# A change to a kernel

A Trainium2 kernel in Tile for eight cores. Each change is traced through the code before it is run; then its result is given, and at the end why.

## The inputs

From the reference program:

~~~python
kernel_name = 'mk_adj_preln_d4_adj_r2_cc2d4e'
~~~

The reference program's inputs, by name, type and shape, before any split over the cores:

~~~text
x: bfloat16 [8, 1024, 128]
adj: bfloat16 [8, 1024, 1024]
L0_gnn_eps: bfloat16 [1]
L0_gnn_W1: bfloat16 [128, 256]
L0_gnn_b1: bfloat16 [256]
L0_gnn_W2: bfloat16 [256, 128]
L0_gnn_b2: bfloat16 [128]
L1_gnn_W: bfloat16 [128, 128]
L1_gnn_b: bfloat16 [128]
L2_gnn_W_q: bfloat16 [128, 128]
L2_gnn_W_k: bfloat16 [128, 128]
L2_gnn_W_v: bfloat16 [128, 128]
L2_gnn_W_e: bfloat16 [8, 1]
L2_gnn_W_o: bfloat16 [128, 128]
L3_gnn_W: bfloat16 [4, 128, 128]
L3_gnn_w1: bfloat16 [4, 128]
L3_gnn_b1: bfloat16 [4]
L3_gnn_w2: bfloat16 [4, 128]
L3_gnn_b2: bfloat16 [4]
L3_gnn_alpha: bfloat16 [4]
L3_gnn_bias: bfloat16 [4, 128]
~~~

## The kernel

This version passes the check below.

~~~python
import concourse.bass as bass
import concourse.tile as tile
from concourse import mybir
from concourse.masks import make_identity
from concourse.kernels.custom_comms.mesh import tile_mesh_allgather_device
F32 = mybir.dt.float32
BF = mybir.dt.bfloat16
ALU = mybir.AluOpType
ACT = mybir.ActivationFunctionType
AX = mybir.AxisListType
P = 128
NT = 8
N = 1024
D = 128
HW = 512
def input_shard_spec():
    core = ("core_a", "core_b", "hbm")
    return {"x": (core, None, None), "adj": (core, None, None)}
def kernel(tc, ins, outs):
    nc = tc.nc
    out = outs[0]
    from contextlib import ExitStack
    with ExitStack() as st:
        cp = st.enter_context(tc.tile_pool(name="const", bufs=1))
        wk = st.enter_context(tc.tile_pool(name="work", bufs=2))
        sm = st.enter_context(tc.tile_pool(name="small", bufs=4))
        ps = st.enter_context(tc.tile_pool(name="psum", bufs=1, space=bass.MemoryType.PSUM))
        ET_ = mybir.EngineType
        yb, every = body(tc, nc, ins, out, cp, wk, sm, ps, lambda: tc.manual_schedule(engines={ET_.PE, ET_.Activation, ET_.DVE}))
        gather(tc, nc, out, yb, every)
def body(tc, nc, ins, out, cp, wk, sm, ps, manual):
    V, S, G, T = nc.vector, nc.scalar, nc.gpsimd, nc.tensor
    def big(dt=F32, shape=None):
        return ps.tile(shape or [P, 1024], dt, name="S", tag="S", bufs=3)
    def small(dt=F32, shape=None, tag=None):
        return ps.tile(shape or [P, 512], dt, name="A", tag="A", bufs=2)
    idb = cp.tile([P, P], BF, name="idb")
    make_identity(nc, idb[:])
    ones = cp.tile([P, P], BF, name="ones")
    G.memset(ones[:], 1.0)
    epsc = cp.tile([P, 1], F32, name="epsc")
    V.memset(epsc[:], 1e-5)
    wrm = cp.tile([P, HW], BF, name="wrm")
    V.memset(wrm[:], 0.001)
    S.preload_act_table_set("natural_log_exp_and_others")
    xb = cp.tile([P, NT, D], BF, name="xb", tag="xb")
    xin = ins["x"][0].rearrange("(a p b) d -> p a b d", a=2, p=P, b=4)
    adj = ins["adj"][0].rearrange("(a p b) m -> a b p m", a=2, p=P, b=4)
    adjN = cp.tile([P, NT, N], BF, name="adjN", tag="adjN")
    W1 = cp.tile([P, 256], BF, name="W1")
    W2 = cp.tile([P, 2, D], BF, name="W2")
    L1W = cp.tile([P, D], BF, name="L1W")
    Wqkvo = cp.tile([P, 4, D], BF, name="Wqkvo")
    W3 = cp.tile([P, 4, D], BF, name="W3")
    sv = cp.tile([P, 23], BF, name="sv")
    b2 = cp.tile([P, D], BF, name="b2")
    l1b = cp.tile([P, D], BF, name="l1b")
    biasb = cp.tile([P, 512], BF, name="biasb")
    w12 = cp.tile([P, 2, 4], BF, name="w12")
    def ld(o, i):
        nc.sync.dma_start(out=o, in_=i)
    def lda(t):
        ld(adjN[:, t, :], adj[t // 4, t % 4])
    ld(xb[:].rearrange("p (a b) d -> p a b d", a=2), xin)
    lda(0)
    ld(sv[:, 0:1], ins["L0_gnn_eps"][:].partition_broadcast(P))
    lda(1)
    ld(sv[:, 1:3], ins["L0_gnn_b1"].rearrange("(k p) -> p k", p=P))
    lda(2)
    ld(b2[:], ins["L0_gnn_b2"][:].partition_broadcast(P))
    lda(3)
    ld(W1[:], ins["L0_gnn_W1"][:, :])
    lda(4)
    ld(W2[:], ins["L0_gnn_W2"].rearrange("(k p) d -> p k d", p=P))
    lda(5)
    lda(6)
    lda(7)
    ld(L1W[:], ins["L1_gnn_W"][:, :])
    for i, nm in enumerate(("q", "k", "v", "o")):
        ld(Wqkvo[:, i, :], ins["L2_gnn_W_" + nm][:, :])
    ld(l1b[:], ins["L1_gnn_b"][:].partition_broadcast(P))
    ld(sv[:, 3:11], ins["L2_gnn_W_e"].rearrange("h o -> (h o)").partition_broadcast(P))
    ld(sv[:, 11:15], ins["L3_gnn_alpha"][:].partition_broadcast(P))
    ld(sv[:, 15:19], ins["L3_gnn_b1"][:].partition_broadcast(P))
    ld(sv[:, 19:23], ins["L3_gnn_b2"][:].partition_broadcast(P))
    ld(W3[:], ins["L3_gnn_W"].rearrange("h f o -> f h o"))
    ld(w12[:, 0, :], ins["L3_gnn_w1"].rearrange("h o -> o h"))
    ld(w12[:, 1, :], ins["L3_gnn_w2"].rearrange("h o -> o h"))
    ld(biasb[:], ins["L3_gnn_bias"].rearrange("h o -> (h o)").partition_broadcast(P))
    xs = cp.tile([P, NT, D], F32, name="xs")
    def ln_bn(src, t0, nt):
        mv = sm.tile([P, NT, 2], F32, name="mv")
        bss = []
        for t in range(t0, t0 + nt):
            bs = sm.tile([P, 6], F32, name="bs", bufs=5)
            V.bn_stats(out=bs[:], in_=src[:, t, :])
            bss.append(bs)
        for k in range(nt):
            V.bn_aggr(out=mv[:, k, :], in_=bss[k][:])
        return mv
    def ln_rs(mv, nt):
        lnv = sm.tile([P, NT], F32, name="lnv")
        S.activation(lnv[:, :nt], mv[:, :nt, 1], ACT.Ln, bias=epsc[:])
        rs = sm.tile([P, NT], F32, name="rs")
        S.activation(rs[:, :nt], lnv[:, :nt], ACT.Exp, scale=-0.5)
        return rs
    def ln_nm(mv, rs, t0, nt, extra=None):
        if extra is not None:
            V.tensor_tensor(rs[:, :nt], rs[:, :nt], extra[:, t0:t0 + nt], op=ALU.mult)
        nm = sm.tile([P, NT], F32, name="nm")
        V.scalar_tensor_tensor(nm[:, :nt], mv[:, :nt, 0], -1.0, rs[:, :nt], op0=ALU.mult, op1=ALU.mult)
        return nm
    def ln_apply(dst, src, t0, nt, rs, nm, nact=2):
        ys = []
        for k in range(nt):
            t = t0 + k
            if k < nact:
                S.activation(dst[:, t, 0:D], src[:, t, :], ACT.Relu, bias=nm[:, k:k + 1], scale=rs[:, k:k + 1])
            else:
                y = sm.tile([P, D], F32, name="lny")
                V.tensor_scalar(y[:], src[:, t, :], rs[:, k:k + 1], nm[:, k:k + 1], op0=ALU.mult, op1=ALU.add)
                ys.append((t, y))
        for t, y in ys:
            V.tensor_scalar(dst[:, t, 0:D], y[:], 0.0, None, op0=ALU.max)
    h0 = cp.tile([P, NT, D], BF, name="h0", tag="hA")
    adjT = cp.tile([P, NT, N], BF, name="adjT")
    svf = cp.tile([P, 23], F32, name="svf")
    eps1, we, al = svf[:, 0:1], svf[:, 3:11], svf[:, 11:15]
    b1 = svf[:, 1:3]
    epsI = cp.tile([P, P], BF, name="epsI")
    weI = cp.tile([P, 8, P], BF, name="weI")
    wT = cp.tile([P, 5, D], BF, name="wT")
    o1 = cp.tile([P, 2, N], BF, name="o1", tag="zp")
    h1 = cp.tile([P, NT, D], BF, name="h1")
    h0T = cp.tile([P, N], BF, name="h0T", tag="h0T")
    deg = cp.tile([P, NT], F32, name="deg")
    dpos = cp.tile([P, NT], F32, name="dpos")
    dinv = cp.tile([P, NT], F32, name="dinv")
    amax = cp.tile([P, NT], BF, name="amax")
    G.tensor_copy(out=svf[:, 0:3], in_=sv[:, 0:3])
    G.tensor_tensor(xs[:], xb[:], b2[:].unsqueeze(1).to_broadcast([P, NT, D]), op=ALU.add)
    def colblk(a, t, b):
        return a[:, t, :].rearrange("p (a q b) -> p a b q", a=2, q=P, b=4)[:, b // 4, b % 4, :]
    def Tst(t):
        pt = small(BF, [P, NT, P])
        for b in range(NT):
            T.transpose(pt[:, b, :], colblk(adjN, t, b), idb[:])
        return pt
    def Tev(t, pt):
        if t % 2 == 0:
            S.copy(out=adjT[:, :, t * P:(t + 1) * P], in_=pt[:])
        else:
            V.tensor_copy(out=adjT[:, :, t * P:(t + 1) * P], in_=pt[:])
    pag = big()
    pdb = big(F32, [P, 2, 512])
    pcc = big(F32, [P, NT, D])
    def Ast(c):
        c0 = c * 256
        pa = pag[:, c0:c0 + 256]
        for m in range(NT):
            T.matmul(pa, lhsT=h0[:, m, :], rhs=adjT[:, m, c0:c0 + 256], start=(m == 0), stop=(m == NT - 1))
            if m < 2:
                T.matmul(pag[:, c0 + m * P:c0 + (m + 1) * P], lhsT=h0[:, 2 * c + m, :], rhs=epsI[:], start=False, stop=False, skip_group_check=True)
    def Aev(c):
        c0 = c * 256
        S.copy(out=h0T[:, c0:c0 + 256], in_=pag[:, c0:c0 + 256])
    def Dmm(c):
        for t in (2 * c, 2 * c + 1):
            for m in range(NT):
                T.matmul(pdb[:, 0, t:t + 1], lhsT=adjT[:, m, t * P:(t + 1) * P], rhs=ones[:, 0:1], start=(m == 0), stop=(m == NT - 1))
    def Dst():
        V.tensor_scalar(deg[:], pdb[:, 0, 0:NT], 1.0, None, op0=ALU.add)
        V.tensor_scalar(dpos[:], deg[:], 0.0, None, op0=ALU.is_gt)
        V.tensor_scalar(dinv[:], deg[:], 1e-18, None, op0=ALU.max)
        S.activation(dinv[:], dinv[:], ACT.Ln)
        S.activation(dinv[:], dinv[:], ACT.Exp, scale=-0.5)
    def Dfin():
        V.tensor_tensor(dinv[:], dinv[:], dpos[:], op=ALU.mult)
    def Bst(c):
        c0 = c * 256
        pa = pdb[:, 1, :].rearrange("p (k n) -> p k n", k=2)
        for k in range(2):
            T.matmul(pa[:, k, :], lhsT=W1[:, k * P:(k + 1) * P], rhs=h0T[:, c0:c0 + 256], start=True, stop=True)
        S.activation(o1[:, 0, c0:c0 + 256], pa[:, 0, :], ACT.Relu, bias=b1[:, 0:1])
        V.tensor_scalar(o1[:, 1, c0:c0 + 256], pa[:, 1, :], b1[:, 1:2], 0.0, op0=ALU.add, op1=ALU.max)
    def Cst(c):
        cs = slice(2 * c, 2 * c + 2)
        for t in (2 * c, 2 * c + 1):
            for k in range(2):
                T.matmul(pcc[:, t, :], lhsT=o1[:, k, t * P:(t + 1) * P], rhs=W2[:, k, :], start=(k == 0), stop=(k == 1))
        V.tensor_tensor(xs[:, cs, :], xs[:, cs, :], pcc[:, cs, :], op=ALU.add)
    def Mx(t):
        m1 = wk.tile([P, 512], BF, name="m1")
        V.tensor_tensor(m1[:], adjN[:, t, 0:512], adjN[:, t, 512:1024], op=ALU.max)
        m2 = wk.tile([P, 256], BF, name="m2")
        V.tensor_tensor(m2[:], m1[:, 0:256], m1[:, 256:512], op=ALU.max)
        V.reduce_max(amax[:, t:t + 1], m2[:], axis=AX.X)
    qkw = cp.tile([P, 2, 2, 4, 32], BF, name="qkw")
    G.memset(qkw[:], 0.0)
    wTr = wT[:].rearrange("p w (g h d) -> p w g h d", g=2, h=4)
    a1T = cp.tile([P, N], BF, name="a1T", tag="aggT")
    h2 = cp.tile([P, NT, D], BF, name="h2", tag="hA")
    h2T = cp.tile([P, N], BF, name="h2T")
    qk = cp.tile([P, 2, 2, N], BF, name="qk", tag="qk")
    vx = cp.tile([P, NT, 8, 17], BF, name="vx")
    maskT = cp.tile([P, NT, N], BF, name="maskT")
    def mask(j):
        V.tensor_scalar(maskT[:, j, :], adjT[:, j, :], 0.0, None, op0=ALU.not_equal)
    def warm(n, ps_):
        for _ in range(n):
            T.matmul(ps_, lhsT=wrm[:, 0:P], rhs=wrm[:], start=True, stop=True)
    def early():
        warm(8, pdb[:, 1, :])
        p0 = Tst(0)
        p1 = Tst(1)
        m0 = ln_bn(xb, 0, 4)
        s0 = ln_rs(m0, 4)
        m1 = ln_bn(xb, 4, 4)
        n0 = ln_nm(m0, s0, 0, 4)
        ln_apply(h0, xb, 0, 4, s0, n0)
        s1 = ln_rs(m1, 4)
        warm(2, pdb[:, 1, :])
        Tev(0, p0)
        n1 = ln_nm(m1, s1, 4, 4)
        Tev(1, p1)
        ln_apply(h0, xb, 4, 4, s1, n1)
        p2 = Tst(2)
        p3 = Tst(3)
        V.scalar_tensor_tensor(epsI[:], idb[:], eps1, idb[:], op0=ALU.mult, op1=ALU.add)
        Tev(2, p2)
        Tev(3, p3)
        Ast(0)
        p4 = Tst(4)
        Aev(0)
        p5 = Tst(5)
        Tev(4, p4)
        Bst(0)
        Tev(5, p5)
        Ast(1)
        Dmm(0)
        Aev(1)
        p6 = Tst(6)
        Cst(0)
        p7 = Tst(7)
        Bst(1)
        Tev(6, p6)
        Tev(7, p7)
        Ast(2)
        Dmm(1)
        Aev(2)
        Cst(1)
        Bst(2)
        Dmm(2)
        Ast(3)
        mA = ln_bn(xs, 0, 4)
        Aev(3)
        Dmm(3)
        Cst(2)
        Dst()
        Bst(3)
        sA = ln_rs(mA, 4)
        pw = small(BF, [P, NT, P])
        T.transpose(pw[:, 4, :], L1W[:], idb[:])
        for i in range(4):
            T.transpose(pw[:, i, :], Wqkvo[:, i, :], idb[:])
        Dfin()
        nA = ln_nm(mA, sA, 0, 4, dinv)
        Cst(3)
        ln_apply(h1, xs, 0, 4, sA, nA, 3)
        mB = ln_bn(xs, 4, 4)
        S.copy(out=wT[:], in_=pw[:, 0:5, :])
        sB = ln_rs(mB, 4)
        pa1 = big()
        def agg1(m):
            for nh in range(2):
                T.matmul(pa1[:, nh * HW:(nh + 1) * HW], lhsT=h1[:, m, :], rhs=adjT[:, m, nh * HW:(nh + 1) * HW], start=(m == 0), stop=(m == NT - 1))
            if m < 7:
                T.matmul(pa1[:, m * P:(m + 1) * P], lhsT=h1[:, m, :], rhs=idb[:], start=False, stop=False, skip_group_check=True)
            if m == 6:
                T.matmul(pa1[:, 7 * P:8 * P], lhsT=h1[:, 7, :], rhs=idb[:], start=False, stop=False, skip_group_check=True)
        for m in range(4):
            agg1(m)
        nB = ln_nm(mB, sB, 4, 4, dinv)
        ln_apply(h1, xs, 4, 4, sB, nB)
        for m in range(4, NT):
            agg1(m)
        V.tensor_scalar(qkw[:, 0, :, :, 0:16], wTr[:, 0], 0.25, None, op0=ALU.mult)
        V.tensor_copy(out=qkw[:, 1, :, :, 0:16], in_=wTr[:, 1])
        mask(0)
        mask(1)
        Mx(0)
        V.tensor_copy(out=a1T[:, 0:HW], in_=pa1[:, 0:HW])
        S.copy(out=a1T[:, HW:N], in_=pa1[:, HW:N])
        pl1 = big(F32, [P, NT, D])
        def W1st(hf):
            for t in range(hf * 4, hf * 4 + 4):
                T.matmul(pl1[:, t, :], lhsT=a1T[:, t * P:(t + 1) * P], rhs=wT[:, 4, :], start=True, stop=True)
        def l1t(hf):
            t0 = hf * 4
            tmp = wk.tile([P, 4, D], F32, name="l1tmp", bufs=1)
            for t in range(t0, t0 + 4):
                V.scalar_tensor_tensor(tmp[:, t - t0, :], pl1[:, t, :], dinv[:, t:t + 1], l1b[:], op0=ALU.mult, op1=ALU.add)
            return tmp
        def l1x(hf, tmp):
            hs = slice(hf * 4, hf * 4 + 4)
            V.scalar_tensor_tensor(xs[:, hs, :], tmp[:], 0.0, xs[:, hs, :], op0=ALU.max, op1=ALU.add)
        W1st(0)
        W1st(1)
        t0_ = l1t(0)
        l1x(0, t0_)
        mA = ln_bn(xs, 0, 4)
        sA = ln_rs(mA, 4)
        warm(6, pdb[:, 1, :])
        t1_ = l1t(1)
        nA = ln_nm(mA, sA, 0, 4)
        ln_apply(h2, xs, 0, 4, sA, nA, 4)
        l1x(1, t1_)
        mB = ln_bn(xs, 4, 4)
        transpose_rows(h2T, h2, 0, 4, act=True)
        sB = ln_rs(mB, 4)
        qkst(0, 0)
        nB = ln_nm(mB, sB, 4, 4)
        vst(0)
        ln_apply(h2, xs, 4, 4, sB, nB, 2)
    G.tensor_copy(out=svf[:, 3:23], in_=sv[:, 3:23])
    for h in range(8):
        G.tensor_scalar(weI[:, h, :], idb[:], we[:, h:h + 1], None, op0=ALU.mult)
    G.memset(vx[:, :, :, 16:17], 1.0)
    def transpose_rows(dst, src, t0, nt, act=False):
        pt = small(BF, [P, NT, P])
        for t in range(t0, t0 + nt):
            T.transpose(pt[:, t - t0, :], src[:, t, 0:D], idb[:])
        (S.copy if act else V.tensor_copy)(out=dst[:, t0 * P:(t0 + nt) * P], in_=pt[:, :nt, :].rearrange("p a b -> p (a b)"))
    def qkst(hf, g):
        sl = slice(hf * HW, (hf + 1) * HW)
        pa = big(F32, [P, 2, 512])
        for w in range(2):
            T.matmul(pa[:, w, :], lhsT=qkw[:, w, g].rearrange("p h d -> p (h d)"), rhs=h2T[:, sl], start=True, stop=True)
        if g == 0:
            V.tensor_copy(out=qk[:, g, 0, sl], in_=pa[:, 0])
            S.copy(out=qk[:, g, 1, sl], in_=pa[:, 1])
        else:
            S.copy(out=qk[:, g, :, sl], in_=pa[:])
    def vst(hf):
        pa = small(F32, [P, 4, 8, 16])
        for q in range(4):
            t = hf * 4 + q
            T.matmul(pa[:, q].rearrange("p h d -> p (h d)"), lhsT=h2T[:, t * P:(t + 1) * P], rhs=wT[:, 2, :], start=True, stop=True)
        V.tensor_copy(out=vx[:, hf * 4:hf * 4 + 4, :, 0:16], in_=pa[:])
    amd = cp.tile([P, NT, P], BF, name="amd", tag="zm")
    amB = cp.tile([P, N], BF, name="amB", tag="h0T")
    dfT = cp.tile([P, NT, N], BF, name="dfT", tag="adjN")
    MT = cp.tile([P, NT, N], BF, name="MT")
    ET = cp.tile([P, NT, N], BF, name="ET")
    W3T = cp.tile([P, 4, D], BF, name="W3T")
    ww1 = cp.tile([P, 4, P], BF, name="ww1")
    ww1f = cp.tile([P, 4], F32, name="ww1f")
    ww2 = cp.tile([P, 4], BF, name="ww2")
    w3s = cp.tile([P, 4, D], BF, name="w3s")
    w3a = cp.tile([P, 4, D], BF, name="w3a")
    oma = cp.tile([P, 4], F32, name="oma")
    i4 = cp.tile([P, 4, P], BF, name="i4")
    G.tensor_copy(out=i4[:], in_=idb[:].unsqueeze(1).to_broadcast([P, 4, P]))
    row0 = cp.tile([P, P], BF, name="row0")
    G.memset(row0[:], 0.0)
    G.memset(row0[0:1, :], 1.0)
    qI = cp.tile([P, P], BF, name="qI")
    bsum = cp.tile([P, 4], F32, name="bsum")
    h3 = cp.tile([P, NT, D + 1], BF, name="h3")
    G.memset(h3[:, :, D:D + 1], 1.0)
    h3T = cp.tile([P, N], BF, name="h3T")
    fts = cp.tile([P, NT, 4, D + 1], BF, name="fts")
    rB = cp.tile([P, 4, N], BF, name="rB")
    tj = cp.tile([P, NT, 4], F32, name="tj")
    vj = cp.tile([P, NT, 4], F32, name="vj")
    def w3prep1():
        pw = small(BF, [P, NT, P])
        for h in range(4):
            T.transpose(pw[:, h, :], W3[:, h, :], idb[:])
        V.tensor_copy(out=W3T[:], in_=pw[:, 0:4, :])
    def w3prep2():
        pf = small(F32, [P, 2, 4])
        for w in range(2):
            for h in range(4):
                T.matmul(pf[:, w, h:h + 1], lhsT=W3T[:, h, :], rhs=w12[:, w, h:h + 1], start=True, stop=True)
        V.tensor_copy(out=ww1f[:], in_=pf[:, 0, :])
        V.tensor_copy(out=ww2[:], in_=pf[:, 1, :])
        G.tensor_copy(out=ww1[:], in_=ww1f[:].unsqueeze(2).to_broadcast([P, 4, P]))
    def w3prep3():
        V.tensor_scalar(oma[:], al, -1.0, 1.0, op0=ALU.mult, op1=ALU.add)
        for h in range(4):
            V.tensor_scalar(w3s[:, h, :], W3[:, h, :], oma[:, h:h + 1], None, op0=ALU.mult)
    def w3prep4():
        for h in range(4):
            V.tensor_scalar(w3a[:, h, :], W3[:, h, :], al[:, h:h + 1], None, op0=ALU.mult)
        V.tensor_scalar(qI[:], idb[:], 0.25, None, op0=ALU.mult)
        V.tensor_tensor(bsum[:], svf[:, 15:19], svf[:, 19:23], op=ALU.add)
    def amx1():
        G.tensor_copy(out=amd[:], in_=amax[:].unsqueeze(2).to_broadcast([P, NT, P]))
    def amx2(hf):
        pm = small()
        for t in range(4):
            T.matmul(pm[:, t * P:(t + 1) * P], lhsT=amd[:, hf * 4 + t, :], rhs=idb[:], start=True, stop=True)
        V.tensor_copy(out=amB[:, hf * HW:(hf + 1) * HW], in_=pm[:])
    def dft(j):
        G.tensor_tensor(dfT[:, j, :], adjT[:, j, :], amB[:], op=ALU.subtract)
    def mtq(j):
        S.activation(MT[:, j, 0:HW], dfT[:, j, 0:HW], ACT.Exp, scale=1e9)
    fill = {}
    def at(step, f):
        fill.setdefault(step, []).append(f)
    at(0, lambda: transpose_rows(h2T, h2, 4, 4, act=True))
    at(0, lambda: (mask(2), mask(3)))
    at(1, lambda: qkst(1, 0))
    at(1, lambda: vst(1))
    at(2, lambda: (mask(4), mask(5)))
    at(3, lambda: qkst(0, 1))
    at(4, lambda: (mask(6), mask(7)))
    at(5, lambda: qkst(1, 1))
    for i in range(7):
        at(6 + i * 2, lambda t=1 + i: Mx(t))
    at(19, amx1)
    at(21, lambda: (amx2(0), amx2(1), [dft(j) for j in range(NT)]))
    at(7, w3prep1)
    at(9, w3prep2)
    at(11, w3prep3)
    at(13, w3prep4)
    for j in range(4):
        at(25 + j * 2, lambda j=j: mtq(j))
    def epilogue(ih, att):
        t0 = ih * 4
        last = ih == 1
        pt = small(BF, [P, 4, P])
        for q in range(4):
            T.transpose(pt[:, q, :], att[:, q, :], idb[:])
        aT = wk.tile([P, 4, P], BF, name="aT")
        V.tensor_copy(out=aT[:], in_=pt[:])
        yield
        po = small(F32, [P, 4, D])
        for q in range(4):
            T.matmul(po[:, q, :], lhsT=aT[:, q, :], rhs=wT[:, 3, :], start=True, stop=True)
        V.tensor_tensor(xs[:, t0:t0 + 4, :], xs[:, t0:t0 + 4, :], po[:], op=ALU.add)
        yield
        mv = ln_bn(xs, t0, 4)
        yield
        rs = ln_rs(mv, 4)
        nm = ln_nm(mv, rs, t0, 4)
        ln_apply(h3, xs, t0, 4, rs, nm, 2 if last else 0)
        yield
        transpose_rows(h3T, h3, t0, 4)
        G.tensor_scalar(xs[:, t0:t0 + 4, :], xs[:, t0:t0 + 4, :], -1.0, None, op0=ALU.add)
        yield
        pf2 = small(F32, [P, 4, 4])
        for q in range(4):
            t = t0 + q
            T.matmul(pf2[:, q, :], lhsT=h3T[:, t * P:(t + 1) * P], rhs=ww2[:], start=True, stop=True)
        S.activation(vj[:, t0:t0 + 4, :], pf2[:], ACT.Exp, scale=0.2)
        f2b = sm.tile([P, 4, 4], F32, name="f2b")
        V.tensor_tensor(f2b[:], pf2[:], bsum[:].unsqueeze(1).to_broadcast([P, 4, 4]), op=ALU.add)
        S.activation(tj[:, t0:t0 + 4, :], f2b[:], ACT.Exp, scale=0.8)
        V.tensor_copy(out=fts[:, t0:t0 + 4, :, D:D + 1], in_=vj[:, t0:t0 + 4, :].unsqueeze(3))
        yield
        for h in range(4):
            pp = small(F32, [P, 512])
            T.matmul(pp[:], lhsT=ww1[:, h, :], rhs=h3T[:, t0 * P:(t0 + 4) * P], start=True, stop=True)
            S.activation(rB[:, h, t0 * P:(t0 + 4) * P], pp[:], ACT.Exp, scale=0.8)
            yield
        for t in range(t0, t0 + 4):
            pp = small(F32, [P, 4, D])
            pf_ = pp[:].rearrange("p h d -> p (h d)")
            T.matmul(pf_, lhsT=h3T[:, t * P:(t + 1) * P], rhs=w3a[:].rearrange("p h d -> p (h d)"), start=True, stop=False)
            T.matmul(pf_, lhsT=row0[:], rhs=biasb[:], start=False, stop=True)
            V.tensor_tensor(fts[:, t, :, 0:D], pp[:], vj[:, t, :].unsqueeze(2).to_broadcast([P, 4, D]), op=ALU.mult)
            yield
    def unit_dve(ih, h, jp, name, tag, bufs, pool=False):
        isl = slice(ih * HW, (ih + 1) * HW)
        u = wk.tile([P, 2, 512], BF, name="u", tag="e", bufs=4)
        for k in range(2):
            V.tensor_scalar(u[:, k, :], rB[:, h, isl], tj[:, jp * 2 + k, h:h + 1], 1.0, op0=ALU.mult, op1=ALU.max)
        w = wk.tile([P, 2, 512], BF, name=name, tag=tag, bufs=bufs)
        (G if pool else V).tensor_tensor(w[:], u[:], MT[:, jp * 2:jp * 2 + 2, isl], op=ALU.mult)
        return w
    pre = {}
    def prework(h, jp):
        pre[h, jp] = unit_dve(0, h, jp, "wa", "wa", 8)
    with manual():
        early()
        pends = []
        epi = None
        cur = {}
        def flush_av():
            ih, g, j, ws = pends.pop(0)
            if j == 0:
                cur["pA"] = small(F32, [P, 4, 4, 17])
                if g == 0:
                    cur["att"] = wk.tile([P, 4, D], BF, name="att")
            pA, att = cur["pA"], cur["att"]
            for hh in range(4):
                for it in range(4):
                    T.matmul(pA[:, it, hh, :], lhsT=ws[hh // 2][:, hh % 2, it * P:(it + 1) * P], rhs=vx[:, j, g * 4 + hh, :], start=(j == 0 and hh == 0 and it == 0), stop=(j == NT - 1), skip_group_check=True)
            if j == NT - 1:
                rc = sm.tile([P, 4, 4, 1], F32, name="rc")
                V.reciprocal(rc[:], pA[:, :, :, 16:17])
                V.tensor_tensor(att[:, :, g * 64:(g + 1) * 64].rearrange("p a (h d) -> p a h d", h=4), pA[:, :, :, 0:16], rc[:].to_broadcast([P, 4, 4, 16]), op=ALU.mult)
                if g == 1:
                    return epilogue(ih, att)
            return None
        step = 0
        for ih in range(2):
            isl = slice(ih * HW, (ih + 1) * HW)
            for g in range(2):
                for j in range(NT):
                    prs = [big(F32, [P, 2, 512]) for _ in range(2)]
                    for hh in range(4):
                        T.matmul(prs[hh // 2][:, hh % 2, :], lhsT=weI[:, g * 4 + hh, :], rhs=adjT[:, j, isl], start=True, stop=False)
                    for hh in range(4):
                        r = 32 * hh
                        T.matmul(prs[hh // 2][:, hh % 2, :], lhsT=qk[r:r + 32, g, 1, j * P:(j + 1) * P], rhs=qk[r:r + 32, g, 0, isl], start=False, stop=True, tile_position=(r, 0))
                    if len(pends) == 2:
                        ne = flush_av()
                        if ne is not None:
                            epi = ne
                        elif epi is not None and next(epi, 1) == 1:
                            epi = None
                    ws = []
                    for pr in range(2):
                        e = wk.tile([P, 2, 512], BF, name="e", tag="e", bufs=4)
                        S.activation(e[:], prs[pr][:], ACT.Exp)
                        w = wk.tile([P, 2, 512], BF, name="w", tag="w", bufs=6)
                        V.tensor_tensor(w[:], e[:], maskT[:, j, isl].unsqueeze(1).to_broadcast([P, 2, 512]), op=ALU.mult)
                        ws.append(w)
                    pends.append((ih, g, j, ws))
                    for f in fill.get(step, []):
                        f()
                    step += 1
        flush_av()
        epi = flush_av()
        n = 0
        jm = 0
        todo = [(h, jp) for h in range(4) for jp in range(2)]
        for _ in epi:
            n += 1
            if todo and n >= 1:
                prework(*todo.pop(0))
            if jm < NT and n not in (3, 5, 6):
                sl_ = slice(0, N) if jm >= 4 else slice(HW, N)
                S.activation(MT[:, jm, sl_], dfT[:, jm, sl_], ACT.Exp, scale=1e9)
                jm += 1
        for q_ in todo:
            prework(*q_)
        base = cp.tile([P, NT, 4, D], BF, name="base", tag="qk")
        GT = cp.tile([P, N], BF, name="GT", tag="aggT")
        yb = cp.tile([P, NT, D], BF, name="yb", tag="xb")
        off = [0, 129, 512, 641]
        for j in range(NT):
            S.activation(ET[:, j, :], dfT[:, j, :], ACT.Exp)
        def view4(pz):
            return pz[:].rearrange("p (b f) -> p b f", b=2)[:, :, 0:258].rearrange("p b (q f) -> p b q f", q=2)
        def gstage(ih):
            pg = big()
            for j in range(NT):
                for q in range(4):
                    t = ih * 4 + q
                    T.matmul(pg[:, off[q]:off[q] + 129], lhsT=ET[:, j, t * P:(t + 1) * P], rhs=h3[:, j, :], start=(j == 0 and q in (0, 2)), stop=(j == NT - 1), skip_group_check=True)
            rg = sm.tile([P, 2, 2, 1], F32, name="rg")
            V.reciprocal(rg[:], view4(pg)[:, :, :, 128:129])
            gn = wk.tile([P, 4, D], BF, name="gn", bufs=1)
            V.tensor_tensor(gn[:].rearrange("p (b q) d -> p b q d", b=2), view4(pg)[:, :, :, 0:128], rg[:].to_broadcast([P, 2, 2, 128]), op=ALU.mult)
            pt = small(BF, [P, NT, P])
            for q in range(4):
                T.transpose(pt[:, q, :], gn[:, q, :], idb[:])
            S.copy(out=GT[:, ih * HW:(ih + 1) * HW], in_=pt[:, 0:4, :].rearrange("p a b -> p (a b)"))
            for q in range(4):
                t = ih * 4 + q
                pb = small()
                T.matmul(pb[:], lhsT=GT[:, t * P:(t + 1) * P], rhs=w3s[:].rearrange("p h d -> p (h d)"), start=True, stop=False)
                T.matmul(pb[:], lhsT=h3T[:, t * P:(t + 1) * P], rhs=i4[:].rearrange("p h d -> p (h d)"), start=False, stop=True)
                S.copy(out=base[:, t].rearrange("p h d -> p (h d)"), in_=pb[:])
        zps = {}
        def fin1(ih, h, pz):
            sc = sm.tile([P, 2, 2, 1], F32, name="sc")
            V.reciprocal(sc[:], view4(pz)[:, :, :, 128:129])
            zs = wk.tile([P, 4, D], BF, name="zs")
            for q in range(4):
                S.activation(zs[:, q, :], pz[:, off[q]:off[q] + 128], ACT.Copy, scale=sc[:, q // 2, q % 2, :])
            zps["zs", h] = zs
        def fin2(ih, h, pz):
            z = wk.tile([P, 4, D], BF, name="z")
            V.tensor_tensor(z[:], zps["zs", h][:], base[:, ih * 4:ih * 4 + 4, h, :], op=ALU.add)
            ez = wk.tile([P, 4, D], BF, name="ez")
            S.activation(ez[:], z[:], ACT.Exp)
            zps["z", h], zps["ez", h] = z, ez
        def fin3(ih, h, pz):
            if h == 0:
                zps["p"] = cp.tile([P, 4, 4, D], BF, name="zp", tag="zp", bufs=1)
                zps["m"] = cp.tile([P, 4, 4, D], BF, name="zm", tag="zm", bufs=1)
                zps["y"] = small()
            zp, zm, py = zps["p"], zps["m"], zps["y"]
            V.tensor_scalar(zp[:, h], zps["z", h][:], 0.0, None, op0=ALU.max)
            V.tensor_scalar(zm[:, h], zps["ez", h][:], 1.0, None, op0=ALU.min)
            T.matmul(py[:], lhsT=qI[:], rhs=zp[:, h].rearrange("p q d -> p (q d)"), start=(h == 0), stop=False)
            T.matmul(py[:], lhsT=qI[:], rhs=zm[:, h].rearrange("p q d -> p (q d)"), start=False, stop=(h == 3))
            if h == 3:
                V.tensor_tensor(yb[:, ih * 4:ih * 4 + 4, :], xs[:, ih * 4:ih * 4 + 4, :], py[:].rearrange("p (q d) -> p q d", q=4), op=ALU.add)
        def mains(pz, h, jp, w, first, last):
            for k in range(2):
                j = jp * 2 + k
                for q in range(4):
                    T.matmul(pz[:, off[q]:off[q] + 129], lhsT=w[:, k, q * P:(q + 1) * P], rhs=fts[:, j, h, :], start=(first and k == 0 and q in (0, 2)), stop=(last and k == 1), skip_group_check=True)
        evs = {}
        lastp = [0]
        pos = [0]
        def tick():
            for f in evs.pop(pos[0], []):
                f()
            pos[0] += 1
        for ih in range(2):
            for h in range(4):
                order = [2, 3] if ih == 0 else [0, 1, 2, 3]
                ws = {jp: pre[h, jp] for jp in range(2)} if ih == 0 else {}
                usepool = order[0] if h < 3 else None
                for jp in order:
                    ws[jp] = unit_dve(ih, h, jp, "w3", "w", 6, pool=(jp == usepool))
                    tick()
                pz = big()
                seq = [jp for jp in range(4) if jp != usepool]
                if usepool is not None:
                    seq.append(usepool)
                for n_, jp in enumerate(seq):
                    mains(pz, h, jp, ws[jp], n_ == 0, n_ == 3)
                if ih == 0 and h == 1:
                    gstage(0)
                p = max(pos[0], lastp[0] + 1)
                if ih == 0 and h < 2:
                    p = 4 + h
                lastp[0] = p
                args = (ih, h, pz)
                for k_, f in enumerate((fin1, fin2, fin3)):
                    evs.setdefault(p + k_ + 1, []).append(lambda f=f, args=args: f(*args))
                if ih == 0 and h == 3:
                    evs.setdefault(p + 3, []).append(lambda: gstage(1))
        while evs:
            tick()
    qs = [nc.scalar, nc.sync]
    every = cp.tile([P, 8, NT * D], BF, name="every", tag="adjN")
    return yb, every
def gather(tc, nc, out, yb, every):
    qs = [nc.scalar, nc.sync]
    tile_mesh_allgather_device(tc, every[:], yb[:].rearrange("p t d -> p (t d)"), "R P F -> S P R F", replica_groups=[list(range(8))])
    ov = out.rearrange("r (a p b) d -> r p a (b d)", a=2, p=P, b=4)
    for r in range(8):
        qs[r % 2].dma_start(out=ov[r], in_=every[:, r, :].rearrange("p (a f) -> p a f", a=2))
~~~

## The check

Each version is built for the chip and then run in the instruction-level simulator with its race detector on. The run must end, and the outputs must be finite and agree with the reference within bounds. A version can fail by a data race, a semaphore race, a deadlock, NaN or inf, wrong values, a read of memory that it has not written, or a refusal by the build. The simulator fills memory that was never written with NaN and refuses most reads of bytes that still belong to an earlier tile. Tile gives a tile its slot at its first write; tiles of one tag take their slots in the order in which the code first writes them, while other ready work may be reordered; a deadlock over slots is found when the kernel is built.

## Change 1, to the kernel above

~~~diff
--- before.py
+++ after.py
@@ -234,24 +234,24 @@
         Aev(0)
         p5 = Tst(5)
         Tev(4, p4)
+        Tev(5, p5)
         Bst(0)
-        Tev(5, p5)
         Ast(1)
-        Dmm(0)
+        p6 = Tst(6)
         Aev(1)
-        p6 = Tst(6)
         Cst(0)
         p7 = Tst(7)
-        Bst(1)
         Tev(6, p6)
         Tev(7, p7)
+        Bst(1)
         Ast(2)
-        Dmm(1)
+        Dmm(0)
         Aev(2)
         Cst(1)
+        Dmm(1)
         Bst(2)
+        Ast(3)
         Dmm(2)
-        Ast(3)
         mA = ln_bn(xs, 0, 4)
         Aev(3)
         Dmm(3)
@@ -259,13 +259,15 @@
         Dst()
         Bst(3)
         sA = ln_rs(mA, 4)
+        warm(4, pdb[:, 1, :])
         pw = small(BF, [P, NT, P])
         T.transpose(pw[:, 4, :], L1W[:], idb[:])
         for i in range(4):
             T.transpose(pw[:, i, :], Wqkvo[:, i, :], idb[:])
         Dfin()
+        Cst(3)
+        warm(6, pdb[:, 1, :])
         nA = ln_nm(mA, sA, 0, 4, dinv)
-        Cst(3)
         ln_apply(h1, xs, 0, 4, sA, nA, 3)
         mB = ln_bn(xs, 4, 4)
         S.copy(out=wT[:], in_=pw[:, 0:5, :])
@@ -286,8 +288,8 @@
             agg1(m)
         V.tensor_scalar(qkw[:, 0, :, :, 0:16], wTr[:, 0], 0.25, None, op0=ALU.mult)
         V.tensor_copy(out=qkw[:, 1, :, :, 0:16], in_=wTr[:, 1])
-        mask(0)
-        mask(1)
+        for j in range(5):
+            mask(j)
         Mx(0)
         V.tensor_copy(out=a1T[:, 0:HW], in_=pa1[:, 0:HW])
         S.copy(out=a1T[:, HW:N], in_=pa1[:, HW:N])
@@ -295,10 +297,11 @@
         def W1st(hf):
             for t in range(hf * 4, hf * 4 + 4):
                 T.matmul(pl1[:, t, :], lhsT=a1T[:, t * P:(t + 1) * P], rhs=wT[:, 4, :], start=True, stop=True)
-        def l1t(hf):
+        def l1t(hf, a, b, tmp=None):
             t0 = hf * 4
-            tmp = wk.tile([P, 4, D], F32, name="l1tmp", bufs=1)
-            for t in range(t0, t0 + 4):
+            if tmp is None:
+                tmp = wk.tile([P, 4, D], F32, name="l1tmp", bufs=1)
+            for t in range(t0 + a, t0 + b):
                 V.scalar_tensor_tensor(tmp[:, t - t0, :], pl1[:, t, :], dinv[:, t:t + 1], l1b[:], op0=ALU.mult, op1=ALU.add)
             return tmp
         def l1x(hf, tmp):
@@ -306,21 +309,22 @@
             V.scalar_tensor_tensor(xs[:, hs, :], tmp[:], 0.0, xs[:, hs, :], op0=ALU.max, op1=ALU.add)
         W1st(0)
         W1st(1)
-        t0_ = l1t(0)
+        t0_ = l1t(0, 0, 4)
         l1x(0, t0_)
         mA = ln_bn(xs, 0, 4)
         sA = ln_rs(mA, 4)
-        warm(6, pdb[:, 1, :])
-        t1_ = l1t(1)
+        warm(12, pdb[:, 1, :])
+        t1_ = l1t(1, 0, 2)
         nA = ln_nm(mA, sA, 0, 4)
-        ln_apply(h2, xs, 0, 4, sA, nA, 4)
+        ln_apply(h2, xs, 0, 4, sA, nA, 2)
+        l1t(1, 2, 4, t1_)
+        transpose_rows(h2T, h2, 0, 4)
         l1x(1, t1_)
         mB = ln_bn(xs, 4, 4)
-        transpose_rows(h2T, h2, 0, 4, act=True)
+        qkst(0, 0)
         sB = ln_rs(mB, 4)
-        qkst(0, 0)
+        vst(0)
         nB = ln_nm(mB, sB, 4, 4)
-        vst(0)
         ln_apply(h2, xs, 4, 4, sB, nB, 2)
     G.tensor_copy(out=svf[:, 3:23], in_=sv[:, 3:23])
     for h in range(8):
@@ -410,23 +414,25 @@
     def at(step, f):
         fill.setdefault(step, []).append(f)
     at(0, lambda: transpose_rows(h2T, h2, 4, 4, act=True))
-    at(0, lambda: (mask(2), mask(3)))
     at(1, lambda: qkst(1, 0))
     at(1, lambda: vst(1))
-    at(2, lambda: (mask(4), mask(5)))
+    at(1, lambda: mask(5))
+    at(2, lambda: (mask(6), mask(7)))
     at(3, lambda: qkst(0, 1))
-    at(4, lambda: (mask(6), mask(7)))
     at(5, lambda: qkst(1, 1))
-    for i in range(7):
-        at(6 + i * 2, lambda t=1 + i: Mx(t))
-    at(19, amx1)
-    at(21, lambda: (amx2(0), amx2(1), [dft(j) for j in range(NT)]))
-    at(7, w3prep1)
-    at(9, w3prep2)
-    at(11, w3prep3)
-    at(13, w3prep4)
+    for i, st_ in enumerate((4, 6, 7, 9, 10, 12, 13)):
+        at(st_, lambda t=1 + i: Mx(t))
+    at(5, w3prep1)
+    at(8, w3prep2)
+    at(8, w3prep3)
+    at(11, w3prep4)
+    at(14, amx1)
+    at(16, lambda: amx2(0))
+    at(17, lambda: (amx2(1), [dft(j) for j in range(NT)]))
     for j in range(4):
-        at(25 + j * 2, lambda j=j: mtq(j))
+        at(24 + j, lambda j=j: mtq(j))
+    for i in range(5):
+        at(27 + i, lambda i=i: prework(i // 2, i % 2, True))
     def epilogue(ih, att):
         t0 = ih * 4
         last = ih == 1
@@ -464,14 +470,16 @@
             pp = small(F32, [P, 512])
             T.matmul(pp[:], lhsT=ww1[:, h, :], rhs=h3T[:, t0 * P:(t0 + 4) * P], start=True, stop=True)
             S.activation(rB[:, h, t0 * P:(t0 + 4) * P], pp[:], ACT.Exp, scale=0.8)
-            yield
+            if h % 2:
+                yield
         for t in range(t0, t0 + 4):
             pp = small(F32, [P, 4, D])
             pf_ = pp[:].rearrange("p h d -> p (h d)")
             T.matmul(pf_, lhsT=h3T[:, t * P:(t + 1) * P], rhs=w3a[:].rearrange("p h d -> p (h d)"), start=True, stop=False)
             T.matmul(pf_, lhsT=row0[:], rhs=biasb[:], start=False, stop=True)
             V.tensor_tensor(fts[:, t, :, 0:D], pp[:], vj[:, t, :].unsqueeze(2).to_broadcast([P, 4, D]), op=ALU.mult)
-            yield
+            if t % 2:
+                yield
     def unit_dve(ih, h, jp, name, tag, bufs, pool=False):
         isl = slice(ih * HW, (ih + 1) * HW)
         u = wk.tile([P, 2, 512], BF, name="u", tag="e", bufs=4)
@@ -481,8 +489,8 @@
         (G if pool else V).tensor_tensor(w[:], u[:], MT[:, jp * 2:jp * 2 + 2, isl], op=ALU.mult)
         return w
     pre = {}
-    def prework(h, jp):
-        pre[h, jp] = unit_dve(0, h, jp, "wa", "wa", 8)
+    def prework(h, jp, pool=False):
+        pre[h, jp] = unit_dve(0, h, jp, "wa", "wa", 8, pool)
     with manual():
         early()
         pends = []
@@ -516,12 +524,11 @@
                     for hh in range(4):
                         r = 32 * hh
                         T.matmul(prs[hh // 2][:, hh % 2, :], lhsT=qk[r:r + 32, g, 1, j * P:(j + 1) * P], rhs=qk[r:r + 32, g, 0, isl], start=False, stop=True, tile_position=(r, 0))
+                    ne = None
                     if len(pends) == 2:
                         ne = flush_av()
                         if ne is not None:
                             epi = ne
-                        elif epi is not None and next(epi, 1) == 1:
-                            epi = None
                     ws = []
                     for pr in range(2):
                         e = wk.tile([P, 2, 512], BF, name="e", tag="e", bufs=4)
@@ -530,6 +537,8 @@
                         V.tensor_tensor(w[:], e[:], maskT[:, j, isl].unsqueeze(1).to_broadcast([P, 2, 512]), op=ALU.mult)
                         ws.append(w)
                     pends.append((ih, g, j, ws))
+                    if epi is not None and ne is None and next(epi, 1) == 1:
+                        epi = None
                     for f in fill.get(step, []):
                         f()
                     step += 1
@@ -537,7 +546,7 @@
         epi = flush_av()
         n = 0
         jm = 0
-        todo = [(h, jp) for h in range(4) for jp in range(2)]
+        todo = [(h, jp) for h in range(4) for jp in range(2)][5:]
         for _ in epi:
             n += 1
             if todo and n >= 1:
~~~

### Trace

1. The hunks, in order.
 - `early`, first hunk: reorders `Tev(5)`, `Bst`, `Dmm`, `Tst(6)`, `Ast(3)`. Touches tag "A" (2 slots), `adjT`, `pag`, `pdb` (bank 0 for degrees, bank 1 for `Bst`), `pcc`.
 - Second: adds `warm(4)` and `warm(6)` on `pdb[:, 1, :]`; moves `Cst(3)` before `nA`.
 - Third: `mask(0..4)` now run in `early`.
 - Fourth and fifth: `l1t` takes a range and an optional tile; `warm(12)`; `ln_apply(h2…)` with nact 2; `transpose_rows` on DVE; `qkst`/`vst` earlier.
 - Sixth: new steps for masks, `Mx`, `w3prep*`, `amx*`, `dft`, `mtq`; five `prework` calls at steps 27 to 31.
 - Seventh: the epilogue yields only when `h % 2` and `t % 2`.
 - Eighth: `prework` gains `pool`.
 - Ninth and tenth: `next(epi, 1)` moves after `pends.append`.
 - Eleventh: `todo` drops its first five entries.

2. First hunk, data order. `Ast(c)` and `Dmm(c)` read `adjT` columns `c*256` to `c*256+255`, which come from `Tev(2c)` and `Tev(2c+1)`. `Ast(1)` needs t=2,3, `Ast(2)` needs 4,5 and `Ast(3)` needs 6,7; all are evacuated earlier in the text. `Dst()` still follows `Dmm(0)` to `Dmm(3)`. Closed.

3. First hunk, slots of "A". Is a third live tile needed? p4 and p5 are live, then `Tev(4, p4)` and `Tev(5, p5)` free both before p6 and p7 are written; `Tev(6)` and `Tev(7)` free those before `pw`. At most two are live, so this closes.

4. Accumulation bits. `Dmm` writes `pdb[:, 0, t]` with a start per column, and each column's eight matmuls finish before the next column starts, so a cleared bit only touches finished columns. `Bst` and `warm` use bank 1 with `start=True, stop=True`. The Trainium skill's PSUM page makes the cleared region one bank by the written quadrants, so bank 0 is untouched. Closed.

5. `warm(4)` follows `Bst(3)`, whose ACT and DVE reads of `pdb[:, 1]` are in the same tile, so Tile orders them. Tag "S": `pag`, `pdb`, `pcc`, then `pa1` needs a free slot; `pag` was last read in `Aev(3)`. `pl1` takes the slot freed by `pcc`, last read in `Cst(3)`. `pdb` stays live up to `warm(12)`, and the next "S" tile, in `qkst(0, 0)`, comes after it. No cycle.

6. `Cst(3)` moved up. It writes `xs[:, 6:8]`; `ln_bn(xs, 4, 4)` comes after it. `nA` reads `mA`, `sA` and `dinv`, none written by `Cst`. Closed.

7. `l1t`. `t1_ = l1t(1, 0, 2)` writes parts 0 and 1 of the single `l1tmp` slot after `l1x(0, t0_)` has read the old one; `l1t(1, 2, 4, t1_)` writes parts 2 and 3 before `l1x(1, t1_)`. All four parts are written. `ln_apply(h2…, 2)` uses two `lny` tiles of four. `transpose_rows(h2T, h2, 0, 4)` follows all four `h2` rows. Closed.

8. Masks. `mask(0..4)` in `early`, 5 at step 1, 6 and 7 at step 2. Step j reads `maskT[:, j]` first at j=5, after step 1; at j=7, after step 2. All eight exist in time.

9. `Mx(1..7)` at 4, 6, 7, 9, 10, 12, 13; `amx1` at 14 reads all of `amax`. `amx2(0)` at 16 and `amx2(1)` at 17 complete `amB` before the `dft` calls in the same lambda. `dfT` shares tag "adjN", last read by `Mx(7)` at 13, so step 17 is late enough. `w3prep1` at 5 precedes `w3prep2` at 8. Closed.

10. Tag "A" in the main loop: `pA` holds one slot, and every fill or epilogue tile is evacuated before the next one, so one other slot serves. Closed.

11. First epilogue. `flush_av` handles item 15 at step 17 and returns it; `ne is None` fails there, so the first `next` is at step 18. Counting yields: `aT` 1, `po` 2, `ln_bn` 3, `ln_apply` 4, `transpose_rows` 5, `pf2` 6, h=1 and h=3 give 7 and 8, t odd gives 9 and 10. Call 6 (`tj`) is at step 23, calls 7 and 8 (`rB`) at 24 and 25, call 10 at 27, exhaustion at 28. It ends before step 31, so nothing is lost when `epi` is replaced.

12. Early `prework`. Step 27 reads MT rows 0,1 and `rB` head 0; step 28 reads MT rows 2,3. `mtq(j)` runs at 24+j, so row 3 is written at 27. Columns 0 to 511 are the ones `mtq` writes. The multiply on Pool has `u`, `MT` and `w` all in SBUF, which the skill allows. `wa` holds 8 tiles of 8 slots. The pairs are (0,0),(0,1),(1,0),(1,1),(2,0), and `todo[5:]` gives (2,1),(3,0),(3,1): eight in all. Closed.

13. The tail loop `for _ in epi` runs the second epilogue. Does the shorter generator still drive everything in the body? The body has `if jm < NT and n not in (3, 5, 6):` followed by `S.activation(MT[:, jm, sl_], …)` and `jm += 1`, which the diff leaves as it was. Before, yields were 6+4+4 = 14, minus 3 skipped gives 11 chances, enough for 8 rows. Now yields are 6+2+2 = 10, so n runs 1 to 10.
 - n=1: jm 0, columns 512 on. n=2: jm 1. n=3 skipped. n=4: jm 2. n=5, 6 skipped.
 - n=7: jm 3. n=8: jm 4, full row. n=9: jm 5. n=10: jm 6.
 - The generator then ends with jm = 7.
 Row 7 is never reached.

14. Is there another writer of `MT[:, 7, :]`? `mtq` is registered with `for j in range(4)`, and writes rows 0 to 3 only. After the loop only `prework(*q_)` over an empty `todo` follows. `MT` has its own default tag, with no memset. No line writes row 7.

15. Is row 7 read? In the final stage with ih=0, `order = [2, 3]`; jp=3 calls `unit_dve(0, 0, 3, …)`, which reads `MT[:, 6:8, 0:512]`. Since `usepool` is 2, this multiply runs on DVE. Its second half is row 7, never written. That memory is NaN-filled, so w would be NaN, enter `mains`, and spread to all of `pz`. The other half is row 6, written at n=10.

16. Weighing. The unwritten `MT[:, 7, :]` is certain on every schedule, because the trip count is fixed when the kernel is traced. Nothing found earlier (slots, PSUM bits, races) fails. The forecast is a read of never-written memory at the first jp=3 unit; NaN in the outputs is its consequence and the nearest alternative naming.

Verdict before the run: it reads memory that it has not written, or goes out of bounds (chance of passing: 3 in 100).

### Result

The version read memory that it had not written, or went out of bounds.

~~~text
concourse.bass_interp.WorkerFailure: Worker process crashed during simulation: 1 (exit code 1), 2 (exit code 1), 3 (exit code 1), 4 (exit code 1), 5 (exit code 1), 6 (exit code 1), 7 (exit code 1), 8 (exit code 1)
Worker 1 raised RuntimeError: Attempt to read data for sbuf tensor MT_198 (id: 46) accessed memory that's partially uninitialized
(The other workers' errors are in this exception's `raised`, and on stderr.)
~~~

## Trying a fix

Steps 13 to 15 found this: `MT_198` is the tile `MT`, "partially uninitialized" because row 7 has no writer. Ten yields less the skips at 3, 5 and 6 give seven chances for eight rows. The repair must supply an eighth; releasing n=5 does so and keeps the shorter epilogue.

~~~diff
--- before.py
+++ after.py
@@ -552,5 +552,5 @@
             if todo and n >= 1:
                 prework(*todo.pop(0))
-            if jm < NT and n not in (3, 5, 6):
+            if jm < NT and n not in (3, 6):
                 sl_ = slice(0, N) if jm >= 4 else slice(HW, N)
                 S.activation(MT[:, jm, sl_], dfT[:, jm, sl_], ACT.Exp, scale=1e9)
~~~

The chances are now n = 1, 2, 4, 5, 7, 8, 9, 10, for rows 0 to 7. Rows 4 to 7 get all columns; rows 0 to 3 get columns from 512, their first half coming from `mtq`. No tile or slot is added, and `dfT` is complete long before. The remaining risk is a fault later than the first read of row 7, which the stopped run never reached; the count itself is exact, with no chance to spare. Chance of passing: 92 in 100.

The patched version passed the check.

The run confirms that an eighth chance removes the unwritten read, and that nothing behind it fails the check; the patched version was not run on a chip. The patch cures the fault and adds no tile. It gives up the skip at n = 5, so one more exponential into `MT` now stands on the Activation queue ahead of the epilogue's `vj` and `tj` ones. The count fits with no trip to spare.

## Why change 1 failed

The deciding rule is that every row read must have been written; it comes from the code and the check. Before the change the epilogue's 14 yields, less 3 skipped, gave 11 chances, and that surplus of three protected row 7 although nothing tied the count to `NT`. By the code a chip would multiply by whatever bytes row 7 held, so its results could be wrong (inferred, not run).

The trace in hindsight. Step 13 decided it, and steps 14 and 15 complete it. The result settles the doubt of step 16 between an unwritten read and NaN: the simulator refused the read itself. The patched version differs only in the skip set of the tail loop, so the slots, PSUM bits and schedule of steps 2 to 12 passed in the simulator too.

To carry over. When a change removes yields from a generator whose consumer does one unit of work per yield, recount the consumer's trips, including the skipped ones, against the rows it must write.
